# A change to a kernel

A Trainium2 kernel in raw Bass. Each change is traced through the code before it is run; then its result is given, and at the end why.

## The inputs

From the reference program:

~~~python
kernel_name = 'mk_recurrent_d4_jaxref_r8_f1b6e8'
~~~

The reference program's inputs, by name, type and shape:

~~~text
L0_attn_x: float32 [8, 512, 128]
L0_attn_Wq: float32 [128, 128]
L0_attn_Wk: float32 [128, 128]
L0_attn_Wv: float32 [128, 128]
L0_attn_Wbeta: float32 [128, 16]
L0_attn_Wg: float32 [128, 128]
L0_attn_Wout: float32 [128, 128]
L0_attn_ln_g: float32 [128]
L0_attn_ln_b: float32 [128]
L0_ffn_cn_w1: float32 [128, 128]
L0_ffn_cn_b1: float32 [128]
L0_ffn_cn_w2: float32 [128, 64]
L0_ffn_cn_b2: float32 [64]
L0_ffn_cn_w3: float32 [64, 32]
L0_ffn_cn_b3: float32 [32]
L0_ffn_cn_w4: float32 [32, 1]
L0_ffn_cn_b4: float32 [1]
L0_ffn_gc_w1: float32 [128, 64]
L0_ffn_gc_b1: float32 [64]
L0_ffn_gc_w2: float32 [64, 32]
L0_ffn_gc_b2: float32 [32]
L0_ffn_gc_w3: float32 [32, 1]
L0_ffn_gc_b3: float32 [1]
L0_ffn_adaptive_range: float32 [1]
L1_attn_ln_w: float32 [2, 128]
L1_attn_ln_b: float32 [2, 128]
L1_attn_Wk: float32 [2, 128, 128]
L1_attn_Wv: float32 [2, 128, 128]
L1_attn_Wr: float32 [2, 128, 128]
L1_attn_Wo: float32 [2, 128, 128]
L1_ffn_wqkv: float32 [2, 128, 1536]
L1_ffn_q_scale: float32 [2, 64]
L1_ffn_k_scale: float32 [2, 64]
L1_ffn_wo: float32 [2, 512, 128]
L1_ffn_ln_g: float32 [2, 128]
L1_ffn_ln_b: float32 [2, 128]
L1_ffn_w1: float32 [2, 128, 682]
L1_ffn_b1: float32 [2, 682]
L1_ffn_w2: float32 [2, 341, 128]
L1_ffn_b2: float32 [2, 128]
L2_attn_in_proj_w: float32 [512, 128]
L2_attn_conv_w: float32 [256, 1, 4]
L2_attn_conv_b: float32 [256]
L2_attn_x_proj_w: float32 [96, 256]
L2_attn_dt_proj_w: float32 [256, 64]
L2_attn_dt_proj_b: float32 [256]
L2_attn_dt_ln_w: float32 [64]
L2_attn_b_ln_w: float32 [16]
L2_attn_c_ln_w: float32 [16]
L2_attn_A_log: float32 [256, 16]
L2_attn_D: float32 [256]
L2_attn_out_proj_w: float32 [128, 256]
L2_ffn_router_w: float32 [128, 4]
L2_ffn_router_b: float32 [4]
L2_ffn_w1: float32 [4, 128, 512]
L2_ffn_w3: float32 [4, 128, 512]
L2_ffn_w2: float32 [4, 512, 128]
L3_attn_Wqkv: float32 [384, 128]
L3_attn_bqkv: float32 [384]
L3_attn_q_gamma: float32 [8]
L3_attn_q_beta: float32 [8]
L3_attn_k_gamma: float32 [8]
L3_attn_k_beta: float32 [8]
L3_attn_alpha: float32 [16]
L3_attn_Wproj: float32 [128, 128]
L3_attn_bproj: float32 [128]
L3_ffn_cn_w1: float32 [128, 128]
L3_ffn_cn_b1: float32 [128]
L3_ffn_cn_w2: float32 [128, 64]
L3_ffn_cn_b2: float32 [64]
L3_ffn_cn_w3: float32 [64, 32]
L3_ffn_cn_b3: float32 [32]
L3_ffn_cn_w4: float32 [32, 1]
L3_ffn_cn_b4: float32 [1]
L3_ffn_gc_w1: float32 [128, 64]
L3_ffn_gc_b1: float32 [64]
L3_ffn_gc_w2: float32 [64, 32]
L3_ffn_gc_b2: float32 [32]
L3_ffn_gc_w3: float32 [32, 1]
L3_ffn_gc_b3: float32 [1]
L3_ffn_adaptive_range: float32 [1]
~~~

## The kernel

This version passes the check below. Parts that the changes do not touch are left out, as marked.

~~~python
from contextlib import ExitStack
import numpy as np
import concourse.bass as bass
from concourse import mybir
F32 = mybir.dt.float32
BF16 = mybir.dt.bfloat16
ALU = mybir.AluOpType
ACT = mybir.ActivationFunctionType
AX = mybir.AxisListType
B, T, D = 8, 512, 128
NT = T // 128
LN_EPS = 1e-5
# ... lines 13 to 17 left out
NS, R = 16, 64
# ... lines 19 to 22 left out
def constants():
    p = np.arange(128)
    c = {}
    c["ident"] = np.eye(128)
# ... lines 27 to 43 left out
    for a, b in ((0, R), (R, R + NS), (R + NS, R + 2 * NS)):
# ... lines 45 to 55 left out
    c["pick"] = (p[:96, None] % 32 == np.arange(32)[None]).astype(float)
# ... lines 57 to 75 left out
def weights(a):
# ... lines 77 to 94 left out
    for i in range(DEPTH):
# ... lines 96 to 108 left out
        for c, (o, m) in enumerate(HCH):
# ... lines 110 to 136 left out
def packed(parts):
    out = np.zeros((128, sum(v.shape[1] for v in parts.values())), np.float32)
    at = 0
    for v in parts.values():
# ... lines 141 to 143 left out
class Steps:
# ... lines 145 to 150 left out
    def clear(self):
        engines = (self.nc.sync, self.nc.scalar, self.nc.vector, self.nc.gpsimd, self.nc.tensor)
        for n, s in enumerate(self.all.values()):
            engines[n % 5].sem_clear(s)
        self.nc.all_engine_barrier()
def build(nc, x_in, w_in, c_in, out, wcols, ccols, upto=99, probe=None):
# ... lines 157 to 159 left out
    with ctx:
# ... lines 161 to 163 left out
        bank = [ctx.enter_context(nc.psum_tensor(f"bank{i}", [128, 512], F32)) for i in range(8)]
        x = sb("x", [128, T])
        xn = sb("xn", [128, T])
        hold = sb("hold", [128, 6, T])
        wk, u, qn, sg, x0, xn0 = (hold[:, i] for i in range(6))
        rot = sb("rot", [128, DEPTH * 4, T])
        pick = ctx.enter_context(nc.sbuf_tensor("pick", [96, 32], BF16))
        a_neg = sb("a_neg", [128, 2 * NS])
# ... lines 172 to 177 left out
        def C(name, r=None):
            o, rows, cols = ccols[name]
            return c_sb[0:(r or rows), o:o + cols]
        def mm(o, lhsT, rhs, start=True, stop=True):
            return nc.tensor.matmul(o, lhsT, rhs, start=start, stop=stop)
        act = nc.scalar.activation
        tt, ts, stt = nc.vector.tensor_tensor, nc.vector.tensor_scalar, nc.vector.scalar_tensor_tensor
        with ExitStack() as c0:
# ... lines 186 to 189 left out
            with nc.Block(no_gpsimd_drain=True) as block:
# ... lines 191 to 196 left out
                def _(pe):
                    pe.wait_ge(S["loaded"], 48)
                    for n, (name, part) in enumerate((name, part) for name in ("gamma", "beta") for part in range(2)):
                        r = nc.tensor.transpose(bank[0][:, 128 * n:128 * n + 128],
                                                W(f"l3_{name}", lo=128 * part, n=128), C("ident"))
                    r.then_inc(S["by_channel"], 1)
                @block.scalar
                def _(a):
                    a.wait_ge(S["loaded"], 48)
                    act(pick[:], C("pick"), ACT.Copy)
# ... lines 207 to 209 left out
                def _(v):
                    nc.vector.memset(x[:], 0.0)
                    v.wait_ge(S["loaded"], 48)
                    for i in range(DEPTH):
                        for n, (table, scale) in enumerate((("cos_q", "qs"), ("sin_q", "qx"), ("cos_k", "ks"), ("sin_k", "kx"))):
                            o = ccols[table][0] - once
                            ts(rot[:, 4 * i + n], tables[:, o:o + T], W(f"l1_{scale}{i}"), None, ALU.mult)
                    for n, lay in enumerate(("L0", "L3")):
# ... lines 218 to 226 left out
                    for n, w3 in enumerate(heads):
# ... lines 228 to 231 left out
                    for n, w3 in enumerate(heads):
                        tt(w3, w3, head_sum[:, n, :, None].to_broadcast([128, 2 * H3, D3]), ALU.subtract)
# ... lines 234 to 236 left out
                    for n, kept in enumerate(("quarter", "group32", "quarter", "group32")):
                        ts(keep[:, n], C(kept), by_channel[:, n:n + 1], None, ALU.mult)
            S.clear()
        def keep_clock(b, n):
            for _ in range(n):
                mm(b[:], C("ident"), rot[:, 0])
        class Norm:
            def __init__(self, S, name, src, dst, sq, rs, banks, gain=None, shift=None):
                self.S, self.n, self.src, self.dst, self.sq, self.rs = S, name, src, dst, sq, rs
                self.xc, self.var, self.gain, self.shift = banks[0:2], banks[2:4], gain, shift
                self.halves = [(e, slice(e * T // 2, (e + 1) * T // 2)) for e in range(2)]
            def pe(self, pe):
                for e, half in self.halves:
                    mm(self.xc[e][:, 0:T // 2], C("centre"), self.src[:, half]).then_inc(self.S[self.n + "_xc"], 1)
                for e, half in self.halves:
                    pe.wait_ge(self.S[self.n + "_sq"], e + 1)
                    mm(self.var[e][:, 0:T // 2], C("mean"), self.sq[:, half]).then_inc(self.S[self.n + "_var"], 1)
            def act(self, a):
                for e, half in self.halves:
                    a.wait_ge(self.S[self.n + "_xc"], e + 1)
                    act(self.sq[:, half], self.xc[e][:, 0:T // 2], ACT.Square).then_inc(self.S[self.n + "_sq"], 1)
                for e, half in self.halves:
                    a.wait_ge(self.S[self.n + "_var"], e + 1)
                    act(self.rs[:, half], self.var[e][:, 0:T // 2], ACT.Ln, bias=C("eps5")).then_inc(self.S[self.n + "_ln"], 1)
                    a.wait_ge(self.S[self.n + "_ln"], e + 1)
                    act(self.rs[:, half], self.rs[:, half], ACT.Exp, scale=-0.5).then_inc(self.S[self.n + "_rs"], 1)
            def dve(self, v):
                done = [self.n + "_half", self.n]
                for e, half in self.halves:
                    v.wait_ge(self.S[self.n + "_rs"], e + 1)
                    dst, xc, rs = self.dst[:, half], self.xc[e][:, 0:T // 2], self.rs[:, half]
                    if self.gain is None:
                        tt(dst, xc, rs, ALU.mult).then_inc(self.S[done[e]], 1)
                    else:
                        stt(dst, xc, self.gain, rs, ALU.mult, ALU.mult).then_inc(self.S[self.n + "_g"], 1)
# ... lines 272 to 311 left out
            def act(self, a):
                S, lay, b, sm, n = self.S, self.lay, self.b, self.sm, self.n
                a.wait_ge(S["gc1"], 1)
                act(sm[0:64, 1:2], b[0][0:64, 0:1], ACT.Gelu, bias=W(lay + "_gc_b1")).then_inc(S["gc1_gelu"], 1)
                yield
                a.wait_ge(S["gc2"], 1)
                act(sm[0:32, 2:3], b[0][0:32, 0:1], ACT.Gelu, bias=W(lay + "_gc_b2")).then_inc(S["gc2_gelu"], 1)
                yield
                a.wait_ge(S["gc3"], 1)
                act(sm[:, 3:4], b[0][:, 0:1], ACT.Tanh, bias=couple[:, n, 3:4], scale=0.5).then_inc(S["gc3_tanh"], 1)
                yield
                for k in range(3):
                    if k:
                        yield
                    a.wait_ge(S["cn1"], k + 1)
                    act(self.h1[:], b[0][:], ACT.Gelu, bias=W(lay + "_cn_b1")).then_inc(S["cn1_gelu"], 1)
                    yield
                    a.wait_ge(S["cn2"], k + 1)
                    act(self.h2[0:64], b[0][0:64], ACT.Gelu, bias=W(lay + "_cn_b2")).then_inc(S["cn2_gelu"], 1)
                    yield
                    a.wait_ge(S["cn3"], k + 1)
                    act(self.h3[0:32], b[0][0:32], ACT.Gelu, bias=W(lay + "_cn_b3")).then_inc(S["cn3_gelu"], 1)
                    yield
                    a.wait_ge(S["cn4"], k + 1)
                    if k > 0:
                        a.wait_ge(S["cycle_c"], k)
                    act(self.th[:], b[0][:], ACT.Tanh, bias=couple[:, n, 0:1], scale=0.5).then_inc(S["tanh"], 1)
                    if self.relieved:
                        if k == 0:
                            a.wait_ge(S["base"], 1)
                        a.wait_ge(S["tanh"], k + 1)
                        act(self.m[:], self.th[:], ACT.Identity, scale=couple[:, n, 2:3],
                            bias=sm[:, 7:8]).then_inc(S["cycle_c"], 1)
                    yield
# ... lines 346 to 381 left out
        def layer1():
            with ExitStack() as c:
                S = Steps(nc, c, "l1")
                t = lambda n, f=T: sb("l1_" + n, [128, f], c)
                sq, rs = t("sq"), t("rs")
                k_sb, kv, state, sr, y, nrm = (hold[:, i] for i in range(6))
                h = [xn] + [t(f"h{i}") for i in range(DEPTH)]
                lx = Norm(S, "xn", x[:], xn[:], sq[:], rs[:], bank[0:4])
# ... lines 390 to 407 left out
                lf = [Norm(S, f"ffn{i}", hs[:], nrm[:], sq[:], rs[:], bank[0:4],
                           W(f"l1_lg{i}"), W(f"l1_lb{i}")) for i in range(DEPTH)]
                with nc.Block(no_gpsimd_drain=True) as block:
                    @block.tensor
                    def _(pe):
# ... lines 413 to 426 left out
                        def attend(i, u):
                            q, e = u // 2, u % 2
                            k = NU * i + u
                            parts = (0, 1) if q else (1,)
# ... lines 431 to 435 left out
                            for f in range(2):
                                for s in range(2):
                                    for d in parts:
                                        r = nc.tensor.transpose(bank[4 + f][:, 128 * (2 * s + d):128 * (2 * s + d) + 128],
                                                                pe_[e][:, 2 * f + s, 128 * d:128 * d + 128], C("ident"))
# ... lines 441 to 447 left out
                            for f in range(2):
                                pe.wait_ge(S["pt"], 2 * k + f + 1)
                                for s in range(2):
                                    j = 2 * f + s
                                    for d in parts:
                                        v2 = vt[:, q - 1 + d, 2 * j + e:2 * j + e + 2, :].rearrange("p h d -> p (h d)")
                                        r = mm(bank[6 + e][:, 65 * j:65 * j + PW], pt[f][:, 2 * s + d], v2[:, 0:PW],
                                               d == parts[0], d == 1)
                                r.then_inc(S["pv"], 1)
                        def turn_outputs(i, q):
                            pe.wait_ge(S["ot"], NU * i + 2 * q + 2)
                            for g in range(4):
                                r = nc.tensor.transpose(bank[4][:, 128 * g:128 * g + 128],
                                                        ot[:, 2 * g:2 * g + 2, :].rearrange("p a d -> p (a d)"), C("ident"))
# ... lines 462 to 464 left out
                        def time_mix(i):
# ... lines 466 to 469 left out
                            mm(bank[7][:], C("mean"), sq[:]).then_inc(S["mix_var"], 1)
# ... lines 471 to 480 left out
                        for i in range(DEPTH):
# ... lines 482 to 537 left out
                            for n, (o, w) in enumerate(HCH):
                                mm(bank[3 + 2 * n][0:w], W(f"l1_w1_{i}", lo=HID + o, n=w), nrm[:]).then_inc(S["gp"], 1)
                                mm(bank[2 + 2 * n][0:w], W(f"l1_w1_{i}", lo=o, n=w), nrm[:]).then_inc(S["ap"], 1)
                            for n, (o, w) in enumerate(HCH):
# ... lines 542 to 545 left out
                    def _(a):
                        nc.scalar.preload_act_table_set("natural_log_exp_and_others")
                        lx.act(a)
                        def time_mix(i):
                            a.wait_ge(S["mix_xc"], i + 1)
                            act(sq[:], bank[6][:], ACT.Square).then_inc(S["mix_sq"], 1)
                            yield
                            a.wait_ge(S["mix_var"], i + 1)
                            act(rs[:], bank[7][:], ACT.Ln, bias=C("eps5")).then_inc(S["mix_ln"], 1)
                            a.wait_ge(S["mix_ln"], i + 1)
                            act(rs[:], rs[:], ACT.Exp, scale=-0.5).then_inc(S["mix_rs"], 1)
                            yield
                            a.wait_ge(S["k"], i + 1)
                            act(k_sb[:], bank[6][:], ACT.Copy, scale=1.0 - 0.95).then_inc(S["k_sb"], 1)
# ... lines 560 to 563 left out
                        for i in range(DEPTH):
# ... lines 565 to 570 left out
                            act(hs[0:64], src[0:64], ACT.Copy).then_inc(S["hs_a"], 1)
# ... lines 572 to 591 left out
                            def fetch_v(q):
                                a.wait_ge(S["vp"], NT * i + q + 1)
                                act(vt[:, q, 0:H1, 0:DH], bank[6 + q % 2][:].rearrange("p (h d) -> p h d", d=DH),
                                    ACT.Copy).then_inc(S["vt"], 1)
                            fetch_v(0)
                            fetch_v(1)
                            def outputs_back(q):
                                a.wait_ge(S["oturn"], NT * i + q + 1)
                                act(of[:, :, 128 * q:128 * q + 128], bank[4][:].rearrange("p (g t) -> p g t", g=4),
                                    ACT.Copy).then_inc(S["of"], 1)
# ... lines 602 to 608 left out
                            for u in range(NU):
                                q, e = u // 2, u % 2
                                k = NU * i + u
                                for f in range(2):
# ... lines 613 to 615 left out
                                    act(pt[f][:, (0 if q else 1)::(1 if q else 2)],
                                        bank[4 + f][:].rearrange("p (s t) -> p s t", s=4)[:, (0 if q else 1)::(1 if q else 2)],
                                        ACT.Copy).then_inc(S["pt"], 1)
# ... lines 619 to 624 left out
                            act(hs[0:64], x1[0:64], ACT.Copy).then_inc(S["hs2_a"], 1)
                            lf[i].act(a)
                            for n, (o, w) in enumerate(HCH):
# ... lines 628 to 632 left out
                        act(rs[:], xf[2][:], ACT.Silu).then_inc(S["gate"], 1)
                    @block.vector
                    def _(v):
# ... lines 636 to 643 left out
                        def time_mix(i):
# ... lines 645 to 647 left out
                            stt(nrm[:], bank[6][:], W(f"l1_ln_w{i}"), rs[:], ALU.mult, ALU.mult).then_inc(S["mix_g"], 1)
# ... lines 649 to 664 left out
                        for i in range(DEPTH):
# ... lines 666 to 692 left out
                            def centre(u):
# ... lines 694 to 698 left out
                                for f in range(2):
                                    v.wait_ge(S["score"], 2 * k + f + 1)
                                    stt(pe_[e][:, 2 * f:2 * f + 2, WIN + n0:256],
                                        bank[2 * e + f][:].rearrange("p (a j) -> p a j", a=2)[:, :, n0:KW], 8.0,
                                        C("band")[:, None, n0:KW].to_broadcast([128, 2, KW - n0]),
# ... lines 704 to 707 left out
                                tt(pe_[e][:, :, WIN + n0:256], pe_[e][:, :, WIN + n0:256],
                                   nmax[e][:, :, None].to_broadcast([128, 4, KW - n0]), ALU.subtract).then_inc(S["centred"], 1)
                            def outputs(u):
                                q, e = u // 2, u % 2
                                k = NU * i + u
                                v.wait_ge(S["pv"], 2 * k + 2)
                                o = bank[6 + e][:, 0:260].rearrange("p (h d) -> p h d", d=65)
                                nc.vector.reciprocal(oinv[:, 4 * e:4 * e + 4, None], o[:, :, 64:65]).then_inc(S["oinv"], 1)
                                v.wait_ge(S["oinv"], k + 1)
                                if k >= 2:
                                    v.wait_ge(S["oturn"], NT * i + q)
                                tt(ot[:, e:H1:2], o[:, :, 0:64],
                                   oinv[:, 4 * e:4 * e + 4, None].to_broadcast([128, 4, 64]), ALU.mult).then_inc(S["ot"], 1)
                            centre(0)
                            centre(1)
                            for u in range(NU):
                                if u + 2 < NU:
                                    centre(u + 2)
                                outputs(u)
                            v.wait_ge(S["attn"], i + 1)
                            tt(x1[:], src[:], bank[0][:], ALU.add).then_inc(S["x1"], 1)
                            v.wait_ge(S["x1"], i + 1)
                            nc.vector.tensor_copy(hs[64:128, 1:T], x1[64:128, 0:T - 1]).then_inc(S["hs2_b"], 1)
                            v.wait_ge(S["hs2_a"], i + 1)
                            v.wait_ge(S["hs2_b"], i + 1)
                            lf[i].dve(v)
                            for n, (o, w) in enumerate(HCH):
                                v.wait_ge(S["gelu"], 3 * i + n + 1)
                                v.wait_ge(S["ap"], 3 * i + n + 1)
                                stt(gg[n][0:w], bank[2 + 2 * n][0:w], W(f"l1_b1a{n}_{i}"), gg[n][0:w], ALU.add,
                                    ALU.mult).then_inc(S["gg"], 1)
                            v.wait_ge(S["ffn_out"], i + 1)
                            stt(xf[i + 1][:], bank[0][:], W(f"l1_b2_{i}"), x1[:], ALU.add, ALU.add).then_inc(S["x2"], 1)
                            v.wait_ge(S["x2"], i + 1)
                        v.wait_ge(S["gate"], 1)
                        v.wait_ge(S["h"], DEPTH)
                        tt(m[:], rs[:], h[2][:], ALU.mult).then_inc(S["m"], 1)
                        v.wait_ge(S["m"], 1)
                        tt(x[:], x[:], m[:], ALU.add).then_inc(S["x_new"], 1)
                    @block.gpsimd
                    def _(g):
                        for k in range(8 * DEPTH):
                            g.wait_ge(S["t1"], k + 1)
                            g.wait_ge(S["t2"], k + 1)
                            nc.gpsimd.tensor_tensor(t1[k % 2][:], t1[k % 2][:], t2[k % 2][:], ALU.add).then_inc(S["t3"], 1)
                S.clear()
        def layer2():
# ... lines 755 to 761 stand in the diff
                u, sg, dt, du = (sb("l2_" + n, [128, 2, T], c) for n in ("u", "sg", "dt", "du"))
# ... lines 763 to 768 stand in the diff
                g3, g4 = (sb("l2_" + n, [128, NT, NE, NE], c) for n in ("gt", "ge"))
                nm = sb("l2_nm", [128, NT], c)
                gt = [sb("l2_gates", [128, NT, NE], c)][0]
                xg = [cv[:, 0], cv[:, 1]]
                h1 = [hold[:, 4], hold[:, 5]]
                hg = [t(f"hg{i}") for i in range(2)]
                with nc.Block(no_gpsimd_drain=True) as block:
                    @block.tensor
                    def _(pe):
                        lx.pe(pe)
                        keep_clock(bank[7], 1)
                        pe.wait_ge(S["xn"], 1)
                        for n in range(4):
                            mm(bank[n][:], W("l2_in", lo=128 * n, n=128), xn[:]).then_inc(S["in"], 1)
                        for q in range(NT):
                            mm(bank[4][:, NE * q:NE * q + NE], xn[:, 128 * q:128 * q + 128], W("l2_router"), True, False)
                            r = mm(bank[4][:, NE * q:NE * q + NE], C("ones_row"), W("l2_router_b"), False, True)
                        r.then_inc(S["logits"], 1)
                        keep_clock(bank[7], 2)
                        for n in range(2):
                            pe.wait_ge(S["u"], n + 1)
                            r = mm(bank[5][0:96], W("l2_xproj", lo=96 * n, n=96), u[:, n], n == 0, n == 1)
                        r.then_inc(S["xproj"], 1)
                        keep_clock(bank[7], 1)
                        pe.wait_ge(S["xsq"], 1)
                        mm(bank[6][0:96], C("rms"), xr[0:96]).then_inc(S["xms"], 1)
                        keep_clock(bank[7], 2)
                        pe.wait_ge(S["xd"], 1)
                        for n in range(2):
                            mm(bank[n][:], W("l2_dt", lo=128 * n, n=128), xd[0:64]).then_inc(S["dtp"], 1)
                        mm(bank[6][0:96], C("three"), xd[0:96]).then_inc(S["three"], 1)
                        pe.wait_ge(S["gates"], 1)
                        pe.wait_ge(S["sg"], 2)
# ... lines 802 to 808 stand in the diff
                               n == NE * FCH - 1).then_inc(S["down"], 1)
                        assert NS == NE * FCH
                        def w1(n):
                            e, k = n // FCH, n % FCH
                            if n >= 2:
                                pe.wait_ge(S["silu"], n - 1)
                            mm(bank[4 + 3 * (n % 2)][:], W(f"l2_w1_{e}", lo=128 * k, n=128), xn[:]).then_inc(S["w1"], 1)
                        for n in range(NS):
                            e, k = n // FCH, n % FCH
                            if k == 0:
                                if e:
                                    pe.wait_ge(S["xg"], e)
                                for q in range(NT):
                                    r = mm(bank[1][:, 128 * q:128 * q + 128], gt[:, q, e:e + 1].to_broadcast([128, 128]),
                                           C("ident"))
                                r.then_inc(S["gbc"], 1)
                            if n == 0:
# ... lines 826 to 838 stand in the diff
                                pe.wait_ge(S["hg"], n)
                            if k == 0:
                                pe.wait_ge(S["xg"], e + 1)
                            mm(bank[5][:], W(f"l2_w3_{e}", lo=128 * k, n=128), xg[e % 2]).then_inc(S["w3"], 1)
                            if n:
                                down(n - 1)
                        gather(NS - 2)
                        gather(NS - 1)
                        down(NS - 1)
                        pe.wait_ge(S["yg"], 2)
                        for n in range(2):
                            r = mm(bank[2][:], W("l2_out", lo=128 * n, n=128), cv[:, n], n == 0, n == 1)
                        r.then_inc(S["s"], 1)
                    @block.scalar
                    def _(a):
                        nc.scalar.preload_act_table_set("natural_log_exp_and_others")
                        lx.act(a)
                        for n in range(2):
                            a.wait_ge(S["in"], n + 1)
                            act(xp[:, n, 1:T + 1], bank[n][:], ACT.Copy).then_inc(S["xp"], 1)
                        for n in range(2):
                            a.wait_ge(S["in"], n + 3)
                            act(sg[:, n], bank[2 + n][:], ACT.Silu).then_inc(S["sg"], 1)
                        for n in range(2):
                            a.wait_ge(S["conv"], n + 1)
                            act(u[:, n], cv[:, n], ACT.Silu).then_inc(S["u"], 1)
                        nc.scalar.preload_act_table_set("natural_log_exp_and_others")
                        a.wait_ge(S["centred"], 1)
                        act(pw[:], lg[:], ACT.Exp).then_inc(S["pw"], 1)
                        a.wait_ge(S["xproj"], 1)
                        act(xr[0:96], bank[5][0:96], ACT.Square).then_inc(S["xsq"], 1)
                        a.wait_ge(S["xms"], 1)
                        act(rs[0:96], bank[6][0:96], ACT.Ln, bias=C("eps6", 96)).then_inc(S["xr_ln"], 1)
                        a.wait_ge(S["xr_ln"], 1)
                        act(rs[0:96], rs[0:96], ACT.Exp, scale=-0.5).then_inc(S["xrs"], 1)
                        for n in range(2):
                            a.wait_ge(S["dtp"], n + 1)
                            act(cv[:, n], bank[n][:], ACT.Abs, bias=W("l2_dt_b", lo=n, n=1)).then_inc(S["dt_abs"], 1)
                        for n in range(2):
                            a.wait_ge(S["dt_abs"], n + 1)
                            act(cv[:, n], cv[:, n], ACT.Exp, scale=-1.0).then_inc(S["dt_exp"], 1)
                        a.wait_ge(S["three"], 1)
                        act(parts[:], bank[6][0:96], ACT.Copy).then_inc(S["parts"], 1)
                        a.wait_ge(S["dt_exp"], 1)
                        act(cv[:, 0], cv[:, 0], ACT.Ln, bias=C("one")).then_inc(S["dt_ln"], 1)
                        a.wait_ge(S["left"], 1)
                        act(mid[:], left[0:96], ACT.Copy).then_inc(S["mid"], 1)
                        a.wait_ge(S["dt_exp"], 2)
                        act(cv[:, 1], cv[:, 1], ACT.Ln, bias=C("one")).then_inc(S["dt_ln"], 1)
                        a.wait_ge(S["mid"], 1)
                        act(parts[32:64], mid[32:64], ACT.Copy).then_inc(S["parts"], 1)
                        nc.scalar.preload_act_table_set("exp_and_others")
                        def expert(n):
                            a.wait_ge(S["w1"], n + 1)
                            if n >= 2:
                                a.wait_ge(S["hg"], n - 1)
# ... lines 895 to 900 stand in the diff
                            if n >= 3:
                                a.wait_ge(S["hc"], n - 2)
                            act(cn[n % 3][:], bank[3][:], ACT.Copy).then_inc(S["cn"], 1)
                            if n >= 2:
                                a.wait_ge(S["h"], 2 * n - 2)
                            for k in range(2):
                                act(da[n % 2][:, k], dt[:, k], ACT.Exp,
                                    scale=a_neg[:, NS * k + n:NS * k + n + 1]).then_inc(S["da"], 1)
                        expert(NS - 1)
                        a.wait_ge(S["down"], NE * FCH)
                        act(rs[:], bank[0][:], ACT.Silu).then_inc(S["gate"], 1)
                    @block.vector
                    def _(v):
                        nc.vector.memset(xp[:, :, 0:1], 0.0).then_inc(S["pads"], 1)
                        nc.vector.memset(xp[:, :, T + 1:T + 3], 0.0).then_inc(S["pads"], 1)
                        lx.dve(v)
                        v.wait_ge(S["pads"], 2)
                        for n in range(2):
                            v.wait_ge(S["xp"], n + 1)
                            ts(cv[:, n], xp[:, n, 0:T], W("l2_conv", lo=4 * n, n=1), W("l2_conv_b", lo=n, n=1),
                               ALU.mult, ALU.add).then_inc(S["tap"], 1)
                            for k in range(1, 4):
                                v.wait_ge(S["tap"], 3 * n + k)
                                r = stt(cv[:, n], xp[:, n, k:k + T], W("l2_conv", lo=4 * n + k, n=1), cv[:, n],
                                        ALU.mult, ALU.add)
                                r.then_inc(S["tap"] if k < 3 else S["conv"], 1)
                        v.wait_ge(S["logits"], 1)
                        l4 = bank[4][:, 0:NT * NE].rearrange("p (q e) -> p q e", e=NE)
                        nc.vector.tensor_reduce(nm[:], l4, AX.X, ALU.max).then_inc(S["lmax"], 1)
                        v.wait_ge(S["lmax"], 1)
                        tt(lg[:], l4, nm[:, :, None].to_broadcast([128, NT, NE]), ALU.subtract).then_inc(S["centred"], 1)
                        v.wait_ge(S["pw"], 1)
                        pf = pw[:, :, None, :].to_broadcast([128, NT, NE, NE])
                        pe_ = pw[:, :, :, None].to_broadcast([128, NT, NE, NE])
                        tt(g3[:], pf, pe_, ALU.is_gt).then_inc(S["gt"], 1)
                        tt(g4[:], pf, pe_, ALU.is_ge).then_inc(S["ge"], 1)
                        v.wait_ge(S["gt"], 1)
                        flat = "p q e f -> p (q e f)"
                        tt(g3[:].rearrange(flat), g3[:].rearrange(flat), C("untie"), ALU.mult).then_inc(S["gt"], 1)
                        v.wait_ge(S["ge"], 1)
                        tt(g4[:].rearrange(flat), g4[:].rearrange(flat), C("tie"), ALU.mult).then_inc(S["ge"], 1)
                        v.wait_ge(S["gt"], 2)
                        v.wait_ge(S["ge"], 2)
                        tt(g3[:], g3[:], g4[:], ALU.add).then_inc(S["gt"], 1)
                        v.wait_ge(S["gt"], 3)
                        nc.vector.tensor_reduce(lg[:], g3[:], AX.X, ALU.add).then_inc(S["rank"], 1)
                        v.wait_ge(S["rank"], 1)
                        stt(gt[:], lg[:], 2.0, pw[:], ALU.is_lt, ALU.mult).then_inc(S["kept"], 1)
                        v.wait_ge(S["kept"], 1)
                        nc.vector.tensor_reduce(nm[:], gt[:], AX.X, ALU.add).then_inc(S["gsum"], 1)
# ... lines 951 to 953 left out
                        stt(gt[:], gt[:], 0.5, nm[:, :, None].to_broadcast([128, NT, NE]), ALU.mult,
                            ALU.mult).then_inc(S["gates"], 1)
                        v.wait_ge(S["xrs"], 1)
                        stt(xd[0:96], bank[5][0:96], W("l2_xln"), rs[0:96], ALU.mult, ALU.mult).then_inc(S["xd"], 1)
                        for n in range(2):
                            v.wait_ge(S["dt_abs"], n + 1)
                            ts(dt[:, n], bank[n][:], W("l2_dt_b", lo=n, n=1), None, ALU.add).then_inc(S["dtz"], 1)
                        v.wait_ge(S["parts"], 1)
                        tt(left[0:96], bank[6][0:96], parts[:], ALU.subtract).then_inc(S["left"], 1)
                        def step_size(n):
                            v.wait_ge(S["dtz"], n + 1)
                            v.wait_ge(S["dt_ln"], n + 1)
                            stt(dt[:, n], dt[:, n], 0.0, cv[:, n], ALU.max, ALU.add).then_inc(S["dt"], 1)
                        def gate(e):
                            v.wait_ge(S["gbc"], e + 1)
                            if e == 0:
                                v.wait_ge(S["dt"], 1)
                            if e >= 2:
                                v.wait_ge(S["w3"], FCH * (e - 1))
                            tt(xg[e % 2], xn[:], bank[1][:], ALU.mult).then_inc(S["xg"], 1)
                        step_size(0)
                        v.wait_ge(S["mid"], 1)
                        v.wait_ge(S["left"], 1)
                        tt(parts[64:96], left[64:96], mid[64:96], ALU.subtract).then_inc(S["parts"], 1)
                        gate(0)
                        step_size(1)
                        for n in range(2):
                            v.wait_ge(S["dt"], n + 1)
                            tt(du[:, n], dt[:, n], u[:, n], ALU.mult).then_inc(S["du"], 1)
                        v.wait_ge(S["du"], 2)
                        def scan(n):
                            for k in range(2):
                                v.wait_ge(S["da"], 2 * n + k + 1)
                                v.wait_ge(S["db"], n + 1)
                                if n >= 2:
                                    v.wait_ge(S["hc"], n - 1)
                                nc.vector.tensor_tensor_scan(hh[n % 2][:, k], da[n % 2][:, k], db[n % 2][:, k], 0.0,
                                                             ALU.mult, ALU.add).then_inc(S["h"], 1)
                        def expert(n):
                            v.wait_ge(S["h1"], n + 1)
                            stt(h1[n % 2][:], h1[n % 2][:], 1.0, bank[4 + 3 * (n % 2)][:], ALU.add, ALU.mult).then_inc(S["silu"], 1)
                            v.wait_ge(S["silu"], n + 1)
                            v.wait_ge(S["w3"], n + 1)
                            if n >= 2:
                                v.wait_ge(S["down"], n - 1)
                            tt(hg[n % 2][:], h1[n % 2][:], bank[5][:], ALU.mult).then_inc(S["hg"], 1)
                        for n in range(NS):
# ... lines 1001 to 1011 stand in the diff
                                scan(n - 1)
# ... lines 1013 to 1020 stand in the diff
                            v.wait_ge(S["yd"], n + 1)
                            tt(cv[:, n], du[:, n], sg[:, n], ALU.mult).then_inc(S["yg"], 1)
                        v.wait_ge(S["s"], 1)
                        v.wait_ge(S["gate"], 1)
                        tt(sq[:], rs[:], bank[2][:], ALU.mult).then_inc(S["m"], 1)
                        v.wait_ge(S["m"], 1)
# ... lines 1027 to 1047 stand in the diff
                S = Steps(nc, c, "l3")
                t = lambda n, f=T: sb("l3_" + n, [128, f], c)
                RS, RM = 6, 4
                sc = [t(f"sc{i}") for i in range(RS)]
                sq, rs = sc[4], sc[5]
                lx = Norm(S, "xn", x[:], xn[:], sq[:], rs[:], bank[4:8])
                cp = Coupling(S, "L3", 1, c, (bank[6], bank[7]), xn[:], relieved=True)
                G = 2 * H3
                qk = sb("l3_qk", [128, 2, NT, D], c)
                qk2 = sb("l3_qk2", [128, 2, NT, D], c)
                mu, var, mx = (sb("l3_" + n, [128, NT * G], c) for n in ("mu", "var", "mx"))
                VW = 11
                vt = sb("l3_v", [128, NT, H3 + VW, D3 + 1], c)
                km = sb("l3_km", [128, 4, T], c)
                qm = hold[:, 0:4]
                qft = t("qft")
                kvm = sb("l3_kvm", [128, H3, D3 + 1], c)
                ol = sb("l3_ol", [128, NT, H3, D3 + 1], c)
                wk_, pp, pt = ([t(f"{n}{i}") for i in range(2)] for n in ("wk", "pp", "pt"))
                ex = [t(f"ex{i}") for i in range(RM)]
                m8 = [sb(f"l3_m8{i}", [128, 4, 8], c) for i in range(RM)]
                nmx = [sb(f"l3_nmx{i}", [128, 1], c) for i in range(RM)]
                og = [sb(f"l3_og{i}", [128, H3, D3 + 1], c) for i in range(2)]
                zs = sb("l3_zs", [128, NT, H3], c)
                den = sb("l3_den", [128, 2, H3], c)
                zi = sb("l3_zi", [128, NT, H3], c)
                oo = qk[:, 0]
                o1 = qk2[:, 0, 0].rearrange("p (h d) -> p h d", d=D3)
                of = qft
                SC = D3 ** -0.5
                g8 = "p q (g d) -> p (q g) d"
                GH = NT * H3
                tiles = [(q, h) for q in range(NT) for h in range(H3)]
                N = len(tiles)
                FIRST = 7
                op = Opening(S, [cp.h1, cp.h2, cp.h3, cp.m, cp.o[0], cp.o[1], cp.h1, cp.h2], bank[0], bank[1], bank[2],
                             bank[6], bank[7])
                OPEN = 26
                cycles = [2 * (FIRST + 7 + 5 * k) + 1 for k in range(3)]
                tops = lambda n, k: 8 * (n // 2) + 2 * k + n % 2 + 1
                rests = lambda n, k: 6 * (n // 2) + 2 * k + n % 2 + 1
                with nc.Block(no_gpsimd_drain=True) as block:
                    @block.sync
                    def _(sp):
                        sp.dma_start(x0, x_in[b + 1]).then_inc(S["x0"], 16)
                    @block.tensor
                    def _(pe):
# ... lines 1095 to 1099 left out
                        for n, part in enumerate((1, 0)):
                            pe.wait_ge(S["qk_n"], n + 1)
                            for q in range(NT):
                                r = nc.tensor.transpose(bank[4 + part][:, 128 * q:128 * q + 128],
                                                        qk[:, part, q], C("ident"))
                            r.then_inc(S["qk_turn"], 1)
                        def linear_kv():
# ... lines 1107 to 1112 left out
                            for q in range(NT):
                                r = nc.tensor.transpose(bank[7][:, 128 * q:128 * q + 128], qk2[:, 0, q], C("ident"))
# ... lines 1115 to 1147 left out
                        for n in range(N):
# ... lines 1149 to 1153 left out
                            for k in range(NT):
                                r = nc.tensor.transpose(bank[3 + n % 2][:, 128 * k:128 * k + 128],
                                                        pp[n % 2][:, 128 * k:128 * k + 128], C("ident"))
# ... lines 1157 to 1187 left out
                        for q in range(NT):
                            r = nc.tensor.transpose(bank[3][:, 128 * q:128 * q + 128], oo[:, q], C("ident"))
# ... lines 1190 to 1193 left out
                    def _(a):
                        def turn_out(a, n):
# ... lines 1196 to 1198 left out
                            act(pt[n % 2][:], bank[3 + n % 2][:], ACT.Copy).then_inc(S["pt"], 1)
# ... lines 1200 to 1205 left out
                        for n, part in enumerate((1, 0)):
# ... lines 1207 to 1220 left out
                        def fetch(n):
# ... lines 1222 to 1224 left out
                            act(sc[n % RS][:], bank[n % 3][:], ACT.Copy).then_inc(S["sc"], 1)
# ... lines 1226 to 1232 left out
                        def take_outputs(q):
# ... lines 1234 to 1236 left out
                            act(og[q % 2][:], bank[5][:, 0:H3 * 9].rearrange("p (h d) -> p h d", d=9),
                                ACT.Copy).then_inc(S["og"], 1)
# ... lines 1239 to 1245 left out
                        for p in range(N // 2):
# ... lines 1247 to 1258 left out
                            if p == 3:
                                a.wait_ge(S["qf_turn"], 1)
                                act(qft[:], bank[7][:], ACT.Copy).then_inc(S["qft"], 1)
# ... lines 1262 to 1285 left out
                        act(of[:], bank[3][:], ACT.Copy).then_inc(S["of"], 1)
                    @block.vector
                    def _(v):
                        def outputs(v, q):
# ... lines 1290 to 1298 left out
                            tt(o1[:], o9[:, :, 0:D3], den[:, 0, :, None].to_broadcast([128, H3, D3]), ALU.mult).then_inc(S["os"], 1)
# ... lines 1300 to 1322 left out
                        wide = lambda z: z[:, :, None].to_broadcast([128, z.shape[1], D3])
                        parts = [(n, part, slice(GH * part, GH * part + GH)) for n, part in enumerate((1, 0))]
                        for n, part, g0 in parts:
# ... lines 1326 to 1328 left out
                        for n, part, g0 in parts:
                            v.wait_ge(S["qk_n"], n + 1)
                            tt(qk2[:, part], qk[:, part], gain[:, part:part + 1].to_broadcast([128, NT, D]),
                               ALU.mult).then_inc(S["qk_g"], 1)
                        for n, part, g0 in parts:
                            v.wait_ge(S["qk_g"], n + 1)
                            tt(qk2[:, part], qk2[:, part], shift[:, part:part + 1].to_broadcast([128, NT, D]),
# ... lines 1336 to 1348 left out
                        def mask_kv():
                            v.wait_ge(S["kv"], 1)
                            tt(kvm[:], bank[6][:, 0:H3 * 9].rearrange("p (h d) -> p h d", d=9),
                               C("headcol")[:, :, None].to_broadcast([128, H3, 9]), ALU.mult).then_inc(S["kvm"], 1)
                        def linear_scale():
# ... lines 1354 to 1364 left out
                            tt(zi[:], zi[:], alpha[:, 1][:, None, :].to_broadcast([128, NT, H3]), ALU.mult).then_inc(S["zi"], 1)
                            v.wait_ge(S["zi"], 3)
                            tt(ol[:, :, :, 0:D3].rearrange("p q h d -> p (q h) d"), ol[:, :, :, 0:D3].rearrange("p q h d -> p (q h) d"),
                               zi[:].rearrange("p q h -> p (q h)")[:, :, None].to_broadcast([128, NT * H3, D3]),
# ... lines 1369 to 1415 left out
                        stt(sq[:], bank[4][:], W("l3_bproj"), cp.th[:], ALU.add, ALU.mult).then_inc(S["m"], 1)
                        v.wait_ge(S["m"], 1)
                        tt(x[:], x[:], sq[:], ALU.add).then_inc(S["x_new"], 1)
# ... lines 1419 to 1443 left out
        class Opening:
            def __init__(self, S, tiles, kb, qb, sums, b2, b3):
                self.S, self.kb, self.qb, self.sums, self.b2, self.b3 = S, kb, qb, sums, b2, b3
                self.sq, self.rs, self.ksq, self.qsq, self.rk, self.rq, self.kn, self.beta = tiles
            def pe(self, pe):
# ... lines 1449 to 1453 left out
                mm(self.b3[:], C("mean"), self.sq[:]).then_inc(S["op_var"], 1)
# ... lines 1455 to 1469 left out
            def act(self, a):
                S = self.S
                a.wait_ge(S["op_xc"], 1)
                act(self.sq[:], self.b2[:], ACT.Square).then_inc(S["op_sq"], 1)
                yield
                a.wait_ge(S["op_var"], 1)
                act(self.rs[:], self.b3[:], ACT.Ln, bias=C("eps5")).then_inc(S["op_ln"], 1)
                a.wait_ge(S["op_ln"], 1)
                act(self.rs[:], self.rs[:], ACT.Exp, scale=-0.5).then_inc(S["op_rs"], 1)
                yield
                a.wait_ge(S["op_b"], 1)
                act(self.beta[:], self.b2[:], ACT.Tanh, scale=0.5).then_inc(S["op_beta"], 1)
                yield
                a.wait_ge(S["op_g"], 1)
                act(sg, self.b3[:], ACT.Silu).then_inc(S["op_sg"], 1)
                a.wait_ge(S["op_k"], 1)
                act(self.ksq[:], self.kb[:], ACT.Square).then_inc(S["op_ksq"], 1)
                yield
                a.wait_ge(S["op_q"], 1)
                act(self.qsq[:], self.qb[:], ACT.Square).then_inc(S["op_qsq"], 1)
                yield
                a.wait_ge(S["op_kss"], 1)
                act(self.rk[:], self.sums[:], ACT.Ln, scale=NORM_SCALE, bias=C("floor")).then_inc(S["op_rk_ln"], 1)
                a.wait_ge(S["op_qss"], 1)
                act(self.rq[:], self.b2[:], ACT.Ln, scale=NORM_SCALE, bias=C("floor")).then_inc(S["op_rq_ln"], 1)
                a.wait_ge(S["op_rk_ln"], 1)
                act(self.rk[:], self.rk[:], ACT.Exp, scale=-0.5, bias=C("norm_back")).then_inc(S["op_rk"], 1)
                a.wait_ge(S["op_rq_ln"], 1)
                act(self.rq[:], self.rq[:], ACT.Exp, scale=-0.5, bias=C("norm_back")).then_inc(S["op_rq"], 1)
            def dve(self, v):
                S = self.S
                v.wait_ge(S["op_rs"], 1)
                tt(xn0, self.b2[:], self.rs[:], ALU.mult).then_inc(S["op_xn"], 1)
# ... lines 1503 to 1537 left out
        with nc.Fori(0, B) as b:
            with ExitStack() as c:
                S = Steps(nc, c, "l0")
                t = lambda n: sb("l0_" + n, [128, T], c)
                sq, rs = t("sq"), t("rs")
# ... lines 1543 to 1549 left out
                lo = Norm(S, "on", osb[:], og[:], sq[:], rs[:], bank[2:6],
                          W("l0_ln_g"), W("l0_ln_b"))
                cp = Coupling(S, "L0", 0, c, (bank[0], bank[1]), xn0)
                with nc.Block(no_gpsimd_drain=True) as block:
# ... lines 1554 to 1585 left out
                    def _(a):
# ... lines 1587 to 1596 left out
                        act(osb[:], bank[6][:], ACT.Copy).then_inc(S["osb"], 1)
# ... lines 1598 to 1662 left out
def columns(parts):
    at, found = 0, {}
    for k, v in parts.items():
# ... lines 1666 to 1681 left out
~~~

## The check

Each version is built for the chip and then run in the instruction-level simulator with its race detector on. The run must end, and the outputs must be finite and agree with the reference within bounds. A version can fail by a data race, a semaphore race, a deadlock, NaN or inf, wrong values, a read of memory that it has not written, or a refusal by the build. The simulator fills memory that was never written with NaN and refuses most reads of bytes that still belong to an earlier tile.

## Change 1, to the kernel above

~~~diff
--- before.py
+++ after.py
@@ -755,7 +755,7 @@
             with ExitStack() as c:
                 S = Steps(nc, c, "l2")
                 t = lambda n, f=T: sb("l2_" + n, [128, f], c)
-                sq, rs, left, y1 = (hold[:, i] for i in range(4))
+                sq, rs, left, bn0 = (hold[:, i] for i in range(4))
                 lx = Norm(S, "xn", x[:], xn[:], sq[:], rs[:], bank[0:4])
                 xp = sb("l2_xp", [128, 2, T + 3], c)
                 cv = sb("l2_cv", [128, 2, T], c)
@@ -763,6 +763,7 @@
                 xr, xd = t("xr"), t("xd")
                 da, db, hh, hc = ([sb(f"l2_{n}{i}", [128, 2, T], c) for i in range(2)] for n in ("da", "db", "h", "hc"))
                 cn = [t(f"cn{i}") for i in range(3)]
+                bn = [bn0, xp[:, 0, 0:T]]
                 parts, mid = (c.enter_context(nc.sbuf_tensor("l2_" + n, [96, T], BF16)) for n in ("parts", "mid"))
                 lg = sb("l2_lg", [128, NT, NE], c)
                 pw = sb("l2_pw", [128, NT, NE], c)
@@ -802,7 +803,8 @@
                         pe.wait_ge(S["dtz"], 2)
                         def gather(n):
                             pe.wait_ge(S["hc"], n + 1)
-                            mm(bank[6][:], C("ident"), hc[n % 2][:, 0], n == 0, n == NS - 1).then_inc(S["y"], 1)
+                            mm(bank[6][:], C("ident"), hc[n % 2][:, 0], n == 0, n == NS - 1)
+                            mm(bank[3][:], C("ident"), hc[n % 2][:, 1], n == 0, n == NS - 1).then_inc(S["y"], 1)
                         def down(n):
                             pe.wait_ge(S["hg"], n + 1)
                             mm(bank[0][:], W(f"l2_w2_{n // FCH}", lo=128 * (n % FCH), n=128), hg[n % 2][:], n == 0,
@@ -826,13 +828,12 @@
                                 w1(0)
                                 pe.wait_ge(S["parts"], 3)
                             if n:
-                                pe.wait_ge(S["db"], n)
+                                pe.wait_ge(S["cn"], n)
                             mm(bank[2][:], pick[:, n:n + 1].to_broadcast([96, 128]), parts[:]).then_inc(S["Bn"], 1)
                             if n:
-                                pe.wait_ge(S["cn"], n)
-                            mm(bank[3][:], pick[:, NS + n:NS + n + 1].to_broadcast([96, 128]), parts[:]).then_inc(S["Cn"], 1)
-                            if n:
                                 w1(n)
+                            pe.wait_ge(S["bn"], n + 1)
+                            mm(bank[2][:], pick[:, NS + n:NS + n + 1].to_broadcast([96, 128]), parts[:]).then_inc(S["Cn"], 1)
                             if n >= 2:
                                 gather(n - 2)
                             if n:
@@ -895,6 +896,10 @@
                             act(h1[n % 2][:], bank[4 + 3 * (n % 2)][:], ACT.Tanh, scale=0.5).then_inc(S["h1"], 1)
                         a.wait_ge(S["dt"], 2)
                         for n in range(NS):
+                            a.wait_ge(S["Bn"], n + 1)
+                            if n >= 2:
+                                a.wait_ge(S["db"], n - 1)
+                            act(bn[n % 2], bank[2][:], ACT.Copy).then_inc(S["bn"], 1)
                             if n:
                                 expert(n - 1)
                             a.wait_ge(S["Cn"], n + 1)
@@ -1001,11 +1006,6 @@
                             e = n // FCH
                             if n:
                                 expert(n - 1)
-                            v.wait_ge(S["Bn"], n + 1)
-                            if n >= 2:
-                                v.wait_ge(S["h"], 2 * n - 2)
-                            tt(db[n % 2][:], du[:], bank[2][:, None, :].to_broadcast([128, 2, T]),
-                               ALU.mult).then_inc(S["db"], 1)
                             if n and n % FCH == 0:
                                 gate(e)
                             if n:
@@ -1013,8 +1013,7 @@
                         expert(NS - 1)
                         scan(NS - 1)
                         v.wait_ge(S["y"], NS)
-                        v.wait_ge(S["y1"], NS - 1)
-                        for n, yn in enumerate((bank[6], y1)):
+                        for n, yn in enumerate((bank[6], bank[3])):
                             stt(du[:, n], u[:, n], W("l2_D", lo=n, n=1), yn[:], ALU.mult, ALU.add).then_inc(S["yd"], 1)
                         v.wait_ge(S["w3"], NE * FCH)
                         for n in range(2):
@@ -1027,21 +1026,23 @@
                         tt(x[:], x[:], sq[:], ALU.add).then_inc(S["x_new"], 1)
                     @block.gpsimd
                     def _(g):
-                        for n in range(NS):
+                        def weigh(n):
                             g.wait_ge(S["h"], 2 * n + 2)
                             g.wait_ge(S["cn"], n + 1)
                             if n >= 2:
                                 g.wait_ge(S["y"], n - 1)
-                                g.wait_ge(S["y1"], n - 1)
-                            nc.gpsimd.tensor_tensor(hc[n % 2][:], hh[n % 2][:],
-                                                    cn[n % 3][:, None, :].to_broadcast([128, 2, T]),
+                            nc.gpsimd.tensor_tensor(hc[n % 2][:], hh[n % 2][:], cn[n % 3][:, None, :].to_broadcast([128, 2, T]),
                                                     ALU.mult).then_inc(S["hc"], 1)
+                        g.wait_ge(S["du"], 2)
+                        for n in range(NS):
+                            g.wait_ge(S["bn"], n + 1)
+                            if n >= 2:
+                                g.wait_ge(S["h"], 2 * n - 2)
+                            nc.gpsimd.tensor_tensor(db[n % 2][:], du[:], bn[n % 2][:, None, :].to_broadcast([128, 2, T]),
+                                                    ALU.mult).then_inc(S["db"], 1)
                             if n:
-                                g.wait_ge(S["hc"], n + 1)
-                                if n >= 2:
-                                    g.wait_ge(S["y1"], n - 1)
-                                nc.gpsimd.tensor_tensor(y1[:], hc[0][:, 1] if n == 1 else y1[:], hc[n % 2][:, 1],
-                                                        ALU.add).then_inc(S["y1"], 1)
+                                weigh(n - 1)
+                        weigh(NS - 1)
                 S.clear()
         def layer3():
             with ExitStack() as c:
~~~

### Trace

1. The hunks in order.
 - Hunk 1: `hold[:, 3]` changes name from `y1` to `bn0`.
 - Hunk 2: adds `bn = [bn0, xp[:, 0, 0:T]]`, two [128, 512] fp32 views with no new allocation.
 - Hunk 3: `gather` gains a second matmul from `hc[n % 2][:, 1]` into `bank[3]`, and `y` is incremented there.
 - Hunk 4: B and C rows now share `bank[2]`. The B matmul waits on `cn` >= n, and the C matmul waits on `bn` >= n+1.
 - Hunk 5: ScalarE copies `bank[2]` to `bn[n % 2]` after `Bn`, and after `db` for n >= 2.
 - Hunk 6: the VectorE product into `db` goes, with its waits on `Bn` and `h`.
 - Hunk 7: the final sum reads `bank[3]` instead of `y1`, and the `y1` wait goes.
 - Hunk 8: GpSimd computes `db` from `bn` and `hc` through `weigh(n)`. The `y1` running sum goes.

2. Does anyone own the bytes of `bn[0]` and `bn[1]` when they are first written? In layer 2, `hold` slots 0 to 2 are `sq, rs, left` and slots 4 and 5 are `h1`, so slot 3 is free. `xp[:, 0, 0:T]` is read by the four convolution taps of n=0. The last increments `conv`, and earlier taps are chained by `tap`. ScalarE runs `a.wait_ge(S["conv"], n + 1)` before the `u` activations, long before `bn[1]`. The overlay is closed by that line. `bn` is written by ScalarE before `g.wait_ge(S["bn"], n + 1)` is met.

3. Are the GpSimd operands legal? `db`, `du` and `bn` are SBUF. The Trainium skill's PSUM page says GpSimd cannot touch PSUM, and the ScalarE copy to `bn` avoids that. `weigh` reads `hh` and `cn`, both SBUF. Legal.

4. Slots of `db` and `bn`. GpSimd trip 2 writes `db[0]` after `h` >= 2, which is both halves of scan(0). Trip 15 writes `db[1]` after `h` >= 28, which covers scan(13). ScalarE at n=2 rewrites `bn[0]` after `db` >= 1, so its reader is done. At n=15 it waits `db` >= 14, the product of trip 13, the last reader of `bn[1]`. VectorE `scan(n)` still waits `db` >= n+1. These close.

5. Does `bank[2]` alternate safely? PE at n=0 writes B, waits `bn` >= 1, then writes C. At n=1 it waits `cn` >= 1, writes B, then `w1(1)` goes to bank 7, then it waits `bn` >= 2 and writes C. The ScalarE `bn` read is ordered before C by `bn`. The wait on `cn` before the next B is meant to protect a ScalarE read of C from `bank[2]`, so the reading line has to be checked.

6. Hunk 5 covers old lines 895 to 900 and ends at `a.wait_ge(S["Cn"], n + 1)`. The lines printed just after are outside every hunk:
 `if n >= 3: a.wait_ge(S["hc"], n - 2)`
 `act(cn[n % 3][:], bank[3][:], ACT.Copy).then_inc(S["cn"], 1)`
 The copy still reads `bank[3]`, while C is now written to `bank[2]`. No other instruction reads C from `bank[2]`.

7. What is in `bank[3]` at n=0? The last write is the input projection `mm(bank[n][:], W("l2_in", ...))` with n=3, read into `sg[:, 1]`. The Norm had used that bank earlier. So `cn[0]` and `cn[1]` receive the gate projection, finite numbers unrelated to C. The bytes were written, so no uninitialised read arises. Both `hc` products are wrong.

8. Does the new write to `bank[3]` collide with that read? Trace the start for progress first.
 - n=0: PE issues B, ScalarE `bn` becomes 1, PE issues C, ScalarE `cn` becomes 1, `da` becomes 2.
 - GpSimd makes `db` 1 once `du` is 2.
 - n=1: PE passes `cn` >= 1, issues B. ScalarE sets `bn` to 2, then runs expert(0) on `w1` >= 1. PE issues C, VectorE makes `hg` 1 from `h1` and `w3`, then scan(0) sets `h` to 2. GpSimd issues `db[1]`, then weigh(0) with `h` >= 2, `cn` >= 1: `hc` 1.
 - n=2: PE passes `cn` >= 2, issues B, `w1(2)` after `silu` >= 1. ScalarE passes `Bn` 3 and `db` 1, sets `bn` to 3, runs expert(1). PE passes `bn` >= 3 and issues C, `Cn` 3.
 No cycle appears, so this point is reached.

9. After `Cn` 3, PE runs `gather(0)`. It waits `hc` >= 1, writes `bank[6]`, then writes `bank[3]` with start true. ScalarE after `Cn` >= 3 copies `bank[3]` to `cn[2]`, with no `hc` wait because n < 3. Is there an edge from the copy to the gather? `hc` 1 depends on `cn` 1 only, and PE last waited on `cn` 2. The third increment of `cn` is awaited by PE only at its n=3. Is there an edge from gather to copy? ScalarE waits at n=2 on `Bn`, `db`, `w1` and `Cn`, all before gather(0) in PE order. Neither direction is ordered.

10. The middle trips repeat it. At n=7 PE gather(5) writes `bank[3]` after `hc` >= 6, while ScalarE's copy waits `Cn` 8 and `hc` 5. The copy for `cn` 8 is not awaited before gather(5), and ScalarE has no wait on `y`. At n=15 gather(13) faces the copy into `cn[0]` likewise. The PSUM page of the Trainium skill says a TensorE write and a ScalarE read in one bank and quadrant at once raise a collision; here both touch all 128 partitions of `bank[3]`.

11. Remaining places. The first gather write to `bank[3]` follows `sg` >= 2, so the old Silu read is closed. Bank 3 and bank 6 each hold one accumulation group over the whole bank, start at gather(0) and stop at gather(15). The final VectorE reads wait `y` >= 16, whose increment sits on the later of the two matmuls; the tensor engine page states that matmuls complete in program order, so bank 6 is covered. `hc[n % 2]` reuse waits `y` >= n-1, which now covers both halves. The rewrite of `du` follows `y` 16, after all `db` products.

12. Weighing. Among the consequences of the untouched copy out of `bank[3]` are wrong C values on every schedule, and an unordered write and read of `bank[3]` at n=2, present in the dependency structure on every schedule and seen by the race detector during the run. The race is met before any comparison. The forecast is a data race on `bank[3]` between `gather(0)` and the third `cn` copy, with wrong values as the fallback.

Verdict before the run: it fails with a data race (chance of passing: 2 in 100).

### Result

The version failed with a data race.

~~~text
PsumBankConflict: PSUM bank conflict (core 0): Activation READ(bank3) and the earlier PE WRITE(bank3) both use PSUM bank 3, partitions 0-31, and nothing orders them: the earlier instruction is PE instruction #547 and engine Activation is only synchronized with PE instructions through #545.
Prior Instruction I-2395 :  PE Matmult out=[dt.float32@bank3_set:[[512, 128], [1, 512]]] in=[dt.float32@l2_hc0_set+512:[[1024, 128], [1, 512]], dt.float32@consts_set:[[3006, 128], [1, 128]]] start_tensor_calc=True stop_tensor_calc=False tile_size=(128, 128) tile_position=(0, 0)  update:S[l2_y]++1
Current Instruction I-2674 : ACT Activation wait:S[l2_Cn]>=3 out=[dt.float32@l2_cn2_set:[[512, 128], [1, 512]]] in=[dt.float32@bank3_set:[[512, 128], [1, 512]], 0, 1, 0] func=ActivationFunctionType.Copy  update:S[l2_cn]++1
~~~

## Trying a fix

Steps 6 and 9 already found it: Activation I-2674, waiting `l2_Cn` >= 3, is the third `cn` copy, and PE I-2395 is `gather(0)` reading `l2_hc0_set+512`. The repair must make that copy read `bank[2]`, where C now lands.

~~~diff
--- before.py
+++ after.py
@@ -906,5 +906,5 @@
                             if n >= 3:
                                 a.wait_ge(S["hc"], n - 2)
-                            act(cn[n % 3][:], bank[3][:], ACT.Copy).then_inc(S["cn"], 1)
+                            act(cn[n % 3][:], bank[2][:], ACT.Copy).then_inc(S["cn"], 1)
                             if n >= 2:
                                 a.wait_ge(S["h"], 2 * n - 2)
~~~

The copy then reads the C row after `Cn`, and PE's wait on `cn` >= n holds back the next B. `bank[3]` is left to the y sum. The output matmul into `bank[2]` comes after the sixteenth `cn` through `hc`, `y` and `yg`. No count or space changes. A waiting cycle was looked for across all four engines and none found; left-out lines and the new GpSimd order are the remaining risk. Chance of passing: 92 in 100.

The patched version passed the check.

The pass confirms that the named pair is gone and that the outputs agree with the reference; the patched version was not run on a chip. The patch cures the fault by pointing the copy at the bank that holds C, and adds no wait. It keeps the whole change. B and C share `bank[2]`, so their matmuls take turns with the copies, as the change intended. No other printed line reads C from PSUM.

## Why change 1 failed

The deciding rule, from the check's message and the PSUM page of the Trainium skill, is that a PE write and a ScalarE read of one bank and quadrant need an order between them. Before the change C itself went to `bank[3]`, its next write waited on `cn`, and `gather` used only `bank[6]`. A run on a chip would give wrong values: such an overlap raises a collision and mostly gives the reader wrong data, and even without overlap `cn[0]` would hold the gate projection.

The trace in hindsight. The forecast was right, and by the true cause. Step 6 found the stale reader, and step 9 decided the case by finding no edge in either direction.

Step 9 has a slip: "`Bn`, `db`, `w1` and `Cn`, all before gather(0) in PE order". `db` is incremented by GpSimd, not PE; the value needed, 1, comes from its trip 0 and follows no gather, so the conclusion stands.

The failing run settles that trip 2 is reached and that the race is reported before any comparison of outputs. The values of step 7 were never compared, and the later trips of step 10 were not reached; the patched version has neither fault. The orderings found in steps 4, 5 and 11 agree with its pass.

To carry over. When a change moves a value to another PSUM bank and gives the old bank a new writer, find every reader of the old bank, including unchanged lines just below a hunk, and check both which bank it names and what orders it against the new writer.
